# A change to a kernel

A Trainium2 kernel in raw Bass for eight cores. Each change is traced through the code before it is run; then its result is given, and at the end why.

## The inputs

From the reference program:

~~~python
kernel_name = 'mk_adaln_d1_jaxref_1024_43c8be'
def setup_inputs(seed: int = 0):
    np.random.seed(seed)
    _w = jnp.asarray
    def _L0_attn_setup():
        import jax, jax.numpy as jnp
        import numpy as np
        D_MODEL, N_HEADS, N_KV, HEAD_DIM, D_LAT = (1024, 8, 2, 128, 32)
        N_REP = N_HEADS // N_KV
        B, T = (2, 2048)
        key = jax.random.key(seed)
        ks = jax.random.split(key, 8)
        s = lambda fan_in: 1.0 / np.sqrt(fan_in)
        return {'x': jax.random.normal(ks[0], (B, T, D_MODEL), jnp.float32), 'wq': jax.random.normal(ks[1], (D_MODEL, N_HEADS * HEAD_DIM), jnp.float32) * s(D_MODEL), 'wk_down': jax.random.normal(ks[2], (D_MODEL, N_KV * D_LAT), jnp.float32) * s(D_MODEL), 'wv_down': jax.random.normal(ks[3], (D_MODEL, N_KV * D_LAT), jnp.float32) * s(D_MODEL), 'wk_up': jax.random.normal(ks[4], (D_LAT, HEAD_DIM), jnp.float32) * s(D_LAT), 'wv_up': jax.random.normal(ks[5], (D_LAT, HEAD_DIM), jnp.float32) * s(D_LAT), 'wo': jax.random.normal(ks[6], (N_HEADS * HEAD_DIM, D_MODEL), jnp.float32) * s(N_HEADS * HEAD_DIM)}
    _L0_attn_in = _L0_attn_setup()
    def _L0_ffn_setup():
        import jax, jax.numpy as jnp
        import numpy as np
        TOP_K = 2
        key = jax.random.key(seed)
        ks = jax.random.split(key, 8)
        B, T, D, H, E = (2, 2048, 1024, 512, 8)
        s = 1.0 / np.sqrt(D)
        return {'x': jax.random.normal(ks[0], (B, T, D), dtype=jnp.float32), 'W_g': jax.random.normal(ks[1], (D, E), dtype=jnp.float32) * s, 'W_gate': jax.random.normal(ks[2], (E, D, H), dtype=jnp.float32) * s, 'W_up': jax.random.normal(ks[3], (E, D, H), dtype=jnp.float32) * s, 'W_down': jax.random.normal(ks[4], (E, H, D), dtype=jnp.float32) * (1.0 / np.sqrt(H)), 'W_shared_gate': jax.random.normal(ks[5], (D, H), dtype=jnp.float32) * s, 'W_shared_up': jax.random.normal(ks[6], (D, H), dtype=jnp.float32) * s, 'W_shared_down': jax.random.normal(ks[7], (H, D), dtype=jnp.float32) * (1.0 / np.sqrt(H))}
    _L0_ffn_in = _L0_ffn_setup()
    _L0_c = _w((lambda *s: np.random.randn(*s).astype(np.float32) * 0.05)(8, 1024))
    _L0_wmod = _w((lambda *s: np.random.randn(*s).astype(np.float32) * 0.05)(1024, 6 * 1024) * (1024 ** -0.5))
    _d = {
        "L0_attn_x": _L0_attn_in["x"],
        "L0_attn_wq": _L0_attn_in["wq"],
        "L0_attn_wk_down": _L0_attn_in["wk_down"],
        "L0_attn_wv_down": _L0_attn_in["wv_down"],
        "L0_attn_wk_up": _L0_attn_in["wk_up"],
        "L0_attn_wv_up": _L0_attn_in["wv_up"],
        "L0_attn_wo": _L0_attn_in["wo"],
        "L0_ffn_W_g": _L0_ffn_in["W_g"],
        "L0_ffn_W_gate": _L0_ffn_in["W_gate"],
        "L0_ffn_W_up": _L0_ffn_in["W_up"],
        "L0_ffn_W_down": _L0_ffn_in["W_down"],
        "L0_ffn_W_shared_gate": _L0_ffn_in["W_shared_gate"],
        "L0_ffn_W_shared_up": _L0_ffn_in["W_shared_up"],
        "L0_ffn_W_shared_down": _L0_ffn_in["W_shared_down"],
        "L0_c": _L0_c,
        "L0_wmod": _L0_wmod,
    }
    _x0 = _d["L0_attn_x"]
    _d["L0_attn_x"] = jax.random.normal(jax.random.fold_in(jax.random.key(seed), 1), (8, 2048, 1024), dtype=_x0.dtype)
    del _x0
    return _d
~~~

## The kernel

This version passes the check below. Parts that the changes do not touch are left out, as marked.

~~~python
import numpy as np
import ml_dtypes
from contextlib import ExitStack
import concourse.bass as bass
import concourse.mybir as mybir
from concourse.bass_utils import run_bass_kernel_spmd
F32 = mybir.dt.float32
BF16 = mybir.dt.bfloat16
AX = mybir.AxisListType.X
ALU = mybir.AluOpType
ACT = mybir.ActivationFunctionType
T = 2048
D = 1024
NQT = T // 128
NDC = D // 128
LAT = 32
E = 8
# ... lines 18 to 24 left out
NT = T // 128
NR = 39
NV = 6
NX = 4
UNITS = [(c, p, j) for c in range(4) for p in range(4) for j in range(4 * c + 4)]
UNO = {u: n for n, u in enumerate(UNITS)}
NU = len(UNITS)
def units_to(c):
    return sum(4 * (4 * b + 4) for b in range(c))
# ... lines 34 to 40 left out
def held(region):
    s = region // 6
    return (E if s == 0 else s - 1), region % 6
# ... lines 44 to 48 left out
def prep_project(c):
    s = [("pj", c, 4, k) for k in range(4)] + [("k2", c)]
    s += [("pj", c, 0, k) for k in range(4)] + [("pj", c, 1, k) for k in range(4)] + [("kn", c)]
    s += [("pj", c, 2, k) for k in range(4)] + [("pj", c, 3, k) for k in range(4)] + [("q2", c)]
# ... lines 53 to 59 stand in the diff
    for step in range(2 * len(tiles) + 5):
        for n, i in enumerate(tiles):
            k = step - 2 * n
            if 0 <= k < 5:
                s += post(i)[k]
    return s
# ... lines 66 to 73 left out
def weave(main, extra):
    s, k = [], 0
    for n, x in enumerate(main):
        s.append(x)
        is_open = x[0] == "pj" and x[3] < 3
        while k < len(extra) * (n + 1) // len(main) and not (is_open and extra[k][0] in ("mr", "wo")):
            s.append(extra[k])
            k += 1
    return s + extra[k:]
def with_weights(s, w):
# ... lines 84 to 90 stand in the diff
        s.append(("u", u))
# ... lines 92 to 110 left out
def merge_early(units, first, n, second):
    heads = []
    for x in units:
        if x[0] == "u":
            heads.append([x])
        else:
# ... lines 117 to 140 stand in the diff
    if t + 1 < NT + NR:
# ... lines 142 to 146 left out
def schedule():
# ... lines 148 to 150 left out
    for dc in range(NDC + 1):
# ... lines 152 to 157 left out
    rows = [[("mr", m, 0), ("mr", m, 1)] for m in range(6)]
# ... lines 159 to 167 left out
    f = weave(prep_turn(3) + prep_project(3), sums[5] + rows[5])
# ... lines 169 to 205 stand in the diff
        if (t - NT) % 2:
# ... lines 207 to 210 left out
def banks(sched):
    rings = ((0, 1, 2, 3, 4, 5, 6, 7), (6, 7), (2, 3))
    phase, n, at = 0, 0, {}
# ... lines 214 to 225 left out
def build_program():
# ... lines 227 to 237 left out
    dwdown = nc.dram_tensor("w_down", [E, HE, D], F32, kind="ExternalInput")
# ... lines 239 to 243 left out
    d_h2 = nc.dram_tensor("h2_rows", [T, D], BF16, kind="Internal")
    dy = nc.dram_tensor("y", [T + 128, D], F32, kind="ExternalOutput")
# ... lines 246 to 265 left out
    with ctx:
        def sb(name, shape, dt):
            return nc.alloc_sbuf_tensor(name, shape, dt)
        def sem(name):
            return ctx.enter_context(nc.semaphore(name))
        base, _top = nc.bump_sbuf(220800)
        def at(name, shape, dt, off):
            return nc.alloc_sbuf_tensor_at(name, shape, dt, offset=base + off)
# ... lines 274 to 280 left out
        def every_fourth(rows, dc):
            o = 512 * (dc // 4)
            return rows[:, o:o + 512].rearrange("p (a u) -> p u a", u=4)[:, dc % 4, :]
# ... lines 284 to 290 stand in the diff
        q_aug = high("q_aug", [128, 2, 2 * D], BF16, 0)
# ... lines 292 to 297 left out
        xTr = [high("xTr%d" % k, [128, NDC, 128], BF16, 4, 2048 * k) for k in range(2)]
# ... lines 299 to 309 left out
        ca_col = high("ca_col", [128, 8], F32, 9, 4032)
# ... lines 311 to 317 stand in the diff
        rsg = high("rsg", [128, 512], F32, 12, 2048)
# ... lines 319 to 322 left out
        xw = [high("xw%d" % k, [128, D], F32, 18 + k) for k in range(NX)]
# ... lines 324 to 326 left out
        wg_bf = high("wg_bf", [128, NDC, 8], BF16, 23, 2560)
# ... lines 328 to 335 stand in the diff
        r_v = high("r_v", [128, NT, E], F32, 23, 1536)
        r_slot = high("r_slot", [128, NT, E], F32, 23, 1536)
# ... lines 338 to 340 left out
        identb = at("identb", [128, 128], BF16, 198656)
        iota = at("iota", [128, 128], BF16, 198912)
        tri = at("tri", [128, 128], BF16, 199168)
        onesb = at("onesb", [128, 128], BF16, 199424)
        lane_c = at("lane_c", [128, 6], F32, 199680)
# ... lines 346 to 349 left out
        xg = at("xg", [128, 2, D], BF16, 200448)
# ... lines 351 to 354 left out
        yb = at("yb", [128, 2, D], F32, 212736)
        r_m = high("r_m", [128, NT], F32, 8, 0)
        r_n = high("r_n", [128, NT], F32, 8, 64)
        r_w = high("r_w", [128, 2, NT], F32, 8, 128)
        r_res = high("r_res", [128, 2, NT], F32, 8, 256)
        r_hi = high("r_hi", [128, 3, 2 * NT], BF16, 8, 384)
        r_cnt = high("r_cnt", [128, 4, E], F32, 8, 576)
# ... lines 362 to 364 left out
        r_rf = high("r_rf", [128, 2 * NT], F32, 8, 1088)
        r_tf = high("r_tf", [128, 2 * NT], F32, 8, 1216)
# ... lines 367 to 370 left out
        r_pad = high("r_pad", [128, NR], F32, 8, 3008)
# ... lines 372 to 379 stand in the diff
        rr = at("rr", [128, 512], F32, 210688)
        sp = [ctx.enter_context(nc.psum_tensor("sp%d" % i, [128, 2, 512], F32)) for i in range(2)]
        ps = [sp[i // 2][:, i % 2, :] for i in range(4)]
        ps += [ctx.enter_context(nc.psum_tensor("ps%d" % i, [128, 512], F32))[:, :] for i in range(4, 8)]
        psb = [p.bitcast(BF16) for p in ps]
        d_const, d_id, d_c = sem("d_const"), sem("d_id"), sem("d_c")
        d_x = [sem("d_x%d" % k) for k in range(NXR)]
        d_mod = [sem("d_mod%d" % k) for k in range(8)]
        d_wup, d_kd, d_kv = sem("d_wup"), sem("d_kd"), sem("d_kv")
        d_wq = [sem("d_wq%d" % k) for k in range(8)]
# ... lines 390 to 392 left out
        d_x1 = [sem("d_x1%d" % k) for k in range(NX)]
        d_h2w = [sem("d_h2w%d" % k) for k in range(2)]
        d_hg = [sem("d_hg%d" % k) for k in range(4)]
        d_yl = [sem("d_yl%d" % k) for k in range(4)]
        d_y = [sem("d_y%d" % k) for k in range(4)]
# ... lines 398 to 405 left out
        p_s, p_pv, p_out = sem("p_s"), sem("p_pv"), sem("p_out")
        p_xr, p_rt, p_rank, p_map = sem("p_xr"), sem("p_rt"), sem("p_rank"), sem("p_map")
        p_xt, p_g, p_u, p_at, p_dn = sem("p_xt"), sem("p_g"), sem("p_u"), sem("p_at"), sem("p_dn")
        v_self, v_init = sem("v_self"), sem("v_init")
        p_row, v_row = sem("p_row"), sem("v_row")
        v_macc, v_mod, v_wup, v_wo = sem("v_macc"), sem("v_mod"), sem("v_wup"), sem("v_wo")
        v_st, v_hT, v_proj = sem("v_st"), sem("v_hT"), sem("v_proj")
        v_k2, v_knm, v_q2, v_kvb = sem("v_k2"), sem("v_knm"), sem("v_q2"), sem("v_kvb")
# ... lines 414 to 428 stand in the diff
            c, o = lo // 512, 512 * (dc % 4) + lo % 512
# ... lines 430 to 437 left out
        with nc.Block() as block:
            @block.sync
            def _(sync):
# ... lines 441 to 460 left out
                def load_x(i):
                    if i == 0:
                        sync.wait_ge(p_wo, 4)
                    if i >= NX:
                        sync.wait_ge(d_x1[i % NX], 16 * (i // NX))
# ... lines 466 to 500 stand in the diff
                        load_mod(n)
# ... lines 502 to 517 left out
                for dch in range(2):
                    sync.wait_ge(d_sc[dch], 16 * NR)
            @block.gpsimd
            def _(gpsimd):
                gpsimd.dma_start(out=wk_in[:], in_=dwkd.ap().rearrange("(p k) n -> p k n", k=8)).then_inc(d_kd, 16)
                gpsimd.dma_start(out=wv_bf[:], in_=dwvd.ap().rearrange("(p k) n -> p k n", k=8)).then_inc(d_kv, 16)
# ... lines 524 to 530 stand in the diff
                def factors(c):
# ... lines 532 to 551 left out
                def fetch(region, e, q):
# ... lines 553 to 556 left out
                    else:
                        side = 2
                        rows = dwdown[e].rearrange("(c p) n -> p c n", p=128)[:, 2 * (q % 2):2 * (q % 2) + 2, :]
                        dst = w_region(region).rearrange("p (c n) -> p c n", c=2)
                    done = d_ws if e == E else d_w7 if e == 7 else d_wm[side]
                    gpsimd.dma_start(out=dst, in_=rows).then_inc(done, 16)
# ... lines 563 to 571 stand in the diff
                            gpsimd.wait_ge(*n1_done(k))
# ... lines 573 to 591 stand in the diff
                        gpsimd.wait_ge(v_tab, 1)
                    elif k in (12, 13):
                        gpsimd.wait_ge(g_wsd, 8)
                        gpsimd.wait_ge(v_row, 8)
                    elif k == 15:
                        gpsimd.wait_ge(p_wup, 1)
                    elif k == 16:
# ... lines 599 to 609 stand in the diff
# ... lines 610 to 612 left out
# ... lines 613 to 625 stand in the diff
                        gpsimd.wait_ge(v_tab, 1)
                        for k in range(2):
                            gpsimd.wait_ge(d_h2w[k], 16 * (NT // 2))
                    gpsimd.wait_ge(p_xt, t - 1)
# ... lines 630 to 632 left out
                dy_half = dy.ap().rearrange("t (h c) -> (t h) c", h=2)
# ... lines 634 to 641 stand in the diff
# ... lines 642 to 646 left out
# ... lines 647 to 653 stand in the diff
# ... lines 654 to 658 left out
                    elif kind == "n1":
# ... lines 660 to 667 stand in the diff
                        add_routed(n)
            @block.tensor
            def _(pe):
                freed = {}
                def claim(b):
                    if b in freed:
                        pe.wait_ge(*freed.pop(b))
# ... lines 675 to 683 left out
                def wq_transpose(dc):
                    pe.wait_ge(d_wq[dc], 16)
                    b = XB[("wqt", dc)]
# ... lines 687 to 693 stand in the diff
# ... lines 694 to 829 left out
                def router_transpose(i):
                    pe.wait_ge(v_h2, i + 1)
                    b = XB[("xr", i)]
                    claim(b)
                    for dc in range(NDC):
# ... lines 835 to 843 stand in the diff
                        t = pe.matmul(ps[b][:, 0:8], xTr[i % 2][:, dc, :], wg_bf[:, dc, :],
                                      start=(dc == 0), stop=(dc == NDC - 1))
                    t.then_inc(p_rt, 1)
                    freed[b] = (v_lg, i + 1)
                def rank():
                    pe.wait_ge(v_top, 1)
                    claim(3)
                    cols = r_sx[:].rearrange("p a b -> p (a b)")
                    end = E * (NT + 1)
                    pe.matmul(ps[3][:, 0:end], onesb[:], cols[:, 0:end], start=True, stop=False)
                    for n in range(2, NT + 1):
                        pe.matmul(ps[3][:, E * n:end], onesb[:], cols[:, E:E + end - E * n],
# ... lines 856 to 878 stand in the diff
                    claim(4)
                    for dc in range(NDC):
                        m = pe.transpose(psb[4][:, 128 * dc:128 * (dc + 1)], every_fourth(rows, dc), identb[:])
                    m.then_inc(p_xt, 1)
# ... lines 883 to 952 left out
                for item in SCHED:
# ... lines 954 to 984 left out
                    elif kind == "rt":
# ... lines 986 to 993 stand in the diff
# ... lines 994 to 1001 left out
            def _(vec):
                done = [0]
                def then(inst):
                    done[0] += 1
                    inst.then_inc(v_self, 1)
                    vec.wait_ge(v_self, done[0])
# ... lines 1008 to 1151 left out
                def router_copy(i):
                    vec.wait_ge(p_xr, i + 1)
                    if i == 0:
                        vec.wait_ge(p_proj, 24)
                    if i >= 2:
                        vec.wait_ge(p_rt, i - 1)
                    vec.tensor_copy(xTr[i % 2][:].rearrange("p a b -> p (a b)"), psb[XB[("xr", i)]]).then_inc(v_xr, 1)
                def logits(i):
                    vec.wait_ge(p_rt, i + 1)
                    vec.tensor_copy(lg[:, i, :], ps[XB[("rt", i)]][:, 0:8]).then_inc(v_lg, 1)
                def per_tile(v):
                    return v[:, :, None].to_broadcast([128, NT, E])
                def top_sub():
                    vec.wait_ge(v_lg, NT)
                    vec.wait_ge(v_h2, NT)
# ... lines 1167 to 1200 stand in the diff
                                           iota[:, None, 0:16].to_broadcast([128, E, 16]), ALU.is_gt))
                    then(vec.reduce_sum(tiles, r_gt[:], axis=AX))
                    then(vec.tensor_tensor(r_lt[:], iota[:, None, 0:E].to_broadcast([128, E, E]),
                                           iota[:, 0:E, None].to_broadcast([128, E, E]), ALU.is_lt))
# ... lines 1205 to 1213 stand in the diff
                    then(vec.tensor_copy(r_si[:], r_sl[:]))
                    then(vec.tensor_scalar(r_ri[:], r_si[:], 127, None, ALU.bitwise_and))
# ... lines 1216 to 1239 stand in the diff
                    then(vec.tensor_scalar(r_pad[:], r_mp[:, 2, :], lane_c[:, 2:3], lane_c[:, 1:2],
# ... lines 1241 to 1255 left out
                def gated(t):
# ... lines 1257 to 1260 left out
                    vec.tensor_tensor(act_s[:], ps[1][:, :], silu_s[:], ALU.mult).then_inc(v_act, 1)
# ... lines 1262 to 1278 stand in the diff
                                                     gbv[:, cols], ALU.mult, ALU.mult).then_inc(v_y, 1)
# ... lines 1280 to 1288 left out
                for item in SCHED:
# ... lines 1290 to 1316 left out
                    elif kind == "stat":
# ... lines 1318 to 1333 stand in the diff
                        gated(n)
# ... lines 1335 to 1337 left out
            def _(act):
# ... lines 1339 to 1408 left out
                def factors(c, p):
                    n = 4 * c + p
                    act.wait_ge(p_pv, UNO[(c, p, 4 * c + 3)] + 1)
# ... lines 1412 to 1415 left out
                    act.activation(rr[64:128, :], rl[64:128, :], ACT.Exp, scale=-1.0).then_inc(a_rd, 1)
# ... lines 1417 to 1430 stand in the diff
                    act.wait_ge(p_at, t + 1)
                    if t >= 2:
                        act.wait_ge(p_dn, 2 * (t - 1))
                    act.copy(actT[:, t % 2, :, :].rearrange("p a b -> p (a b)"), psb[5][:, 0:512]).then_inc(a_aT, 1)
# ... lines 1435 to 1441 left out
                for item in SCHED:
# ... lines 1443 to 1455 left out
                    elif kind == "u":
# ... lines 1457 to 1466 stand in the diff
                        x_copy(n)
# ... lines 1468 to 1503 left out
~~~

## The check

Each version is built for the chip and then run in the instruction-level simulator with its race detector on. The run must end, and the outputs must be finite and agree with the reference within bounds. A version can fail by a data race, a semaphore race, a deadlock, NaN or inf, wrong values, a read of memory that it has not written, or a refusal by the build. The simulator fills memory that was never written with NaN and refuses most reads of bytes that still belong to an earlier tile.

## Change 1, to the kernel above

~~~diff
--- before.py
+++ after.py
@@ -53,7 +53,7 @@
     s += [("pj", c, 5, k) for k in range(4)] + [("qn", c)]
     return s
 def post(i):
-    ahead = [("ldx", i + 2)] if i + 2 < NT else []
+    ahead = [("ldx", i + 2)] if i + 2 < 14 else []
     return [ahead + [("out", i, 0), ("out", i, 1)], [("stat", i)], [("n", i)], [("xr", i)], [("rt", i)]]
 def post_run(tiles):
     s = []
@@ -84,7 +84,7 @@
     return spread(s, w) if w else s
 LOW, UPP = 0, 24
 def loads(pages, half):
-    return [("w", half + k) for k in pages if held(half + k) not in ((E, 4), (E, 5))]
+    return [("w", half, k) for k in pages if half or held(k) not in ((E, 4), (E, 5))]
 def attention(c):
     s = []
     for u in range(units_to(c), units_to(c + 1)):
@@ -117,24 +117,39 @@
             heads[-1].append(x)
     cut = sum(len(h) for h in heads[:n])
     return merge(units[:cut], first) + merge(units[cut:], second)
-SLOT = {t: t % 4 if t < 12 else t % 2 for t in range(NT)}
-EARLIER = {t: [b for b in range(t) if SLOT[b] == SLOT[t]] for t in range(NT)}
-USES = [sum(SLOT[t] == k for t in range(NT)) for k in range(4)]
-def shared_tile(t):
+ORDER = (0, 1, 2, 12, 3, 13, 4, 14, 5, 15, 6, 7, 8, 9, 10, 11)
+KEPT = 12
+H_AT = [((2, 3, 0, 1)[t % 4] if t < 8 else t % 2) for t in range(NT)]
+H_PREV = [[b for b in range(t) if H_AT[b] == H_AT[t]] for t in range(NT)]
+LOADED = [t for t in range(NT) if ORDER[t] < KEPT]
+Y_AT = dict(zip(LOADED, (0, 1, 2, 0, 1, 2, 0, 1, 2, 0, 1, 0)))
+Y_PREV = {t: [b for b in LOADED if b < t and Y_AT[b] == Y_AT[t]] for t in LOADED}
+Y_USES = [sum(Y_AT[t] == k for t in LOADED) for k in range(3)]
+PLACE = {2: 10, 10: 2, 8: 11, 11: 8}
+def shared_tile(t, rest, sort):
     s = [("g", t)]
     if t:
         s.append(("at", t - 1))
+    if t < 4:
+        s += [("out", 12 + t, 0), ("out", 12 + t, 1), ("stat", 12 + t)]
     s.append(("u2", t))
+    if t < 4:
+        s.append(("n", 12 + t))
+    s += sort[:1]
     if t + 1 < NT:
         s.append(("xt", t + 1))
+    if 1 <= t < 5:
+        s.append(("xr", 11 + t))
+    s += sort[1:2]
     if t:
         s.append(("dn", t - 1))
+    if 1 <= t < 5:
+        s.append(("rt", 11 + t))
+    s += sort[2:] + rest
     if t + 3 < NT:
         s.append(("lh", t + 3))
-    if 2 < t + 2 < 14:
+    if t + 2 in Y_AT:
         s.append(("ly", t + 2))
-    if t in (13, 14):
-        s.append(("ly", t + 1))
     return s
 def routed_tile(t):
     s = [("g", t), ("at", t - 1), ("u2", t)]
@@ -169,37 +184,24 @@
     f = with_weights(f, loads((12, 13, 14, 15), LOW) + loads((20, 21), LOW))
     f += [("ldx", 0), ("ldx", 1)] + with_weights(post_run(range(0, 3)), loads((22, 23), LOW) + loads((6, 14), UPP))
     s += merge(attention(2), f)
-    f = with_weights(post_run(range(3, 12)), loads(range(8), LOW) + loads((0,), UPP))
+    f = with_weights(post_run(range(3, 12)), loads(range(8), LOW))
     w = [("lws", 0), ("lws", 1)]
     for n in range(8):
         w += [("wsd", n)] + ([("lws", n + 2)] if n < 6 else [])
-    f = weave(f, w) + loads((12, 13), UPP)
+    f = weave(f, w) + loads((12, 13), UPP) + [("ldx", 14), ("ldx", 15)]
+    f += [("lh", 0), ("lh", 1), ("ly", 0), ("ly", 1)]
     s += merge(attention(3), f)
-    s += [("pv", NU - 2), ("pv", NU - 1), ("nz", 3, 3), ("tail", 0)]
-    s += [("lh", 0), ("lh", 1), ("lh", 2), ("ly", 0), ("ly", 1), ("ly", 2)]
-    rest = {n: [] for n in range(-1, NT)}
-    for n, i in enumerate(range(12, 16)):
-        for k in range(5):
-            rest[n - 1 + (k + 1) // 2 if k else n - 1] += post(i)[k]
-    s += rest[-1]
-    s.append(("xt", 0))
-    early = loads((20, 21, 22, 4, 5), UPP)
-    late = loads((7, 9, 10, 11, 18, 19, 8, 23, 1, 2, 3), UPP)
+    s += [("pv", NU - 2), ("pv", NU - 1), ("nz", 3, 3), ("tail", 0), ("xt", 0)]
+    s += [("lh", 2), ("ly", 2)] + loads((9, 1, 3), UPP)
+    rest = {3: loads((7, 10, 11), UPP), 5: loads((0, 18), UPP), 6: loads((19,), UPP), 8: loads((20,), UPP),
+            11: loads((21,), UPP), 13: [("s_f", 0)] + loads((4, 5, 22), UPP)}
+    sort = {4: [("none", 0), ("none", 0), ("s_a", 0)], 5: [("s_b", 0)], 6: [("s_b", 1)],
+            7: [("s_d", 0), ("s_c", 0), ("s_d", 1)], 8: [("s_d", 2)],
+            9: [("hot", 0)], 10: [("hot", 1), ("map", 0)], 11: [("hot", 2), ("map", 1)], 12: [("hot", 3), ("map", 2)],
+            13: [("none", 0), ("map", 3)]}
     for t in range(NT):
-        s += shared_tile(t)
-        s += rest[t]
-        if t == 4:
-            s += [("s_a", 0), ("s_b", 0)] + early
-        if t == 5:
-            s += [("s_c", 0), ("s_d", 0)]
-        if t == 7:
-            s.append(("s_e", 0))
-        if t == 8:
-            s.append(("s_f", 0))
-        if t >= 8:
-            s += late[:2]
-            del late[:2]
-    s += [("gat", NT), ("gat", NT + 1), ("xt", NT), ("gat", NT + 2)]
+        s += shared_tile(t, rest.get(t, []), sort.get(t, []))
+    s += [("gat", NT), ("gat", NT + 1)] + loads((8, 23, 2), UPP) + [("xt", NT), ("gat", NT + 2)]
     last = [("w7", q) for q in range(6)]
     for t in range(NT, NT + NR):
         s += routed_tile(t)
@@ -284,7 +286,7 @@
         def low(name, shape, dt, page, off=0):
             return at(name, shape, dt, 4096 * (LOW + page) + off)
         def high(name, shape, dt, page, off=0):
-            return at(name, shape, dt, 4096 * (UPP + page) + off)
+            return at(name, shape, dt, 4096 * (UPP + PLACE.get(page, page)) + off)
         wm = low("wm", [128, 8, D], F32, 0)
         xr = low("xr", [128, NXR, D], F32, 8)
         hT = low("hT", [128, 8, 2 * D], BF16, 16)
@@ -311,7 +313,7 @@
         knm = high("knm", [8, 2, 4], F32, 9, 4064)
         wqT = high("wqT", [128, 2, 8, 128], BF16, 10)
         wo_pk = high("wo_pk", [128, 2, D], BF16, 10)
-        wq_in = high("wq_in", [128, 4, 2 * D], BF16, 11)
+        wq_in = [high("wq_in%d" % k, [128, 2 * D], BF16, 11 + k) for k in range(4)]
         q2 = high("q2", [128, 4, 512], BF16, 11)
         lnt = high("lnt", [128, D], F32, 11)
         wsd_in = [high("wsd_in%d" % k, [128, 512], F32, 12 + k) for k in range(2)]
@@ -328,8 +330,8 @@
         st_bn = high("st_bn", [128, 2, 2, 6], F32, 23, 2688)
         st_mv = high("st_mv", [128, NT, 2], F32, 23, 2784)
         st_l = high("st_l", [128, NQT, 4], F32, 23, 3040)
-        r_map = [high("r_map%d" % k, [128, 8, NV, NR], BF16, pg) for k, pg in enumerate((7, 9, 10, 11))]
-        r_col = [high("r_col%d" % k, [128, NT, 128], BF16, 18 + k) for k in range(2)]
+        r_map = [high("r_map%d" % k, [128, 8, NV, NR], BF16, 4 + k) for k in range(2)]
+        r_col = [high("r_col%d" % k, [128, 8, 128], BF16, 22, 2048 * k) for k in range(2)]
         r_p = high("r_p", [128, NT, E], F32, 23)
         r_s1 = high("r_s1", [128, NT, E], F32, 23, 512)
         r_s2 = high("r_s2", [128, NT, E], F32, 23, 1024)
@@ -372,8 +374,8 @@
         r_ex = high("r_ex", [128, 3, NR], F32, 8, 3168)
         nb = at("nb", [128, 4, D], BF16, 212736)
         pT = at("pT", [128, 4, 2, 512], BF16, 200448)
-        h_rows = [xg[:, 0, :], xg[:, 1, :]] + [high("h_rows%d" % k, [128, D], BF16, 1, 2048 * (k - 2))[:, :] for k in (2, 3)]
-        y_rows = [yb[:, 0, :], yb[:, 1, :]] + [high("y_rows%d" % k, [128, D], F32, k)[:, :] for k in (2, 3)]
+        h_rows = [xg[:, 0, :], xg[:, 1, :]] + [high("h_rows%d" % k, [128, D], BF16, 0, 2048 * (k - 2))[:, :] for k in (2, 3)]
+        y_rows = [yb[:, 0, :], yb[:, 1, :], high("y_rows2", [128, D], F32, 2)[:, :]]
         nln = at("nln", [8, 512], F32, 208640)
         bbf = at("bbf", [8, 512], BF16, 210688)
         rl = at("rl", [128, 512], F32, 208640)
@@ -414,15 +416,20 @@
         v_z, v_x1, v_xr, v_h2 = sem("v_z"), sem("v_x1"), sem("v_xr"), sem("v_h2")
         v_mv, v_ln, v_lg = sem("v_mv"), sem("v_ln"), sem("v_lg")
         v_sub, v_top, v_hot, v_tab = sem("v_sub"), sem("v_top"), sem("v_hot"), sem("v_tab")
+        v_slot, v_col = sem("v_slot"), sem("v_col")
         v_act, v_y = sem("v_act"), sem("v_y")
         a_c, a_n1, a_hT = sem("a_c"), sem("a_n1"), sem("a_hT")
         a_wqT, a_wq, a_proj, a_bd = sem("a_wqT"), sem("a_wq"), sem("a_proj"), sem("a_bd")
         a_exp, a_ln, a_rd, a_rexp, a_silu = sem("a_exp"), sem("a_ln"), sem("a_rd"), sem("a_rexp"), sem("a_silu")
-        a_xt, a_aT, a_hot = sem("a_xt"), sem("a_aT"), sem("a_hot")
+        a_xt, a_aT, a_hot, a_xr = sem("a_xt"), sem("a_aT"), sem("a_hot"), sem("a_xr")
         g_rs1, g_rstd, g_n1 = sem("g_rs1"), sem("g_rstd"), sem("g_n1")
         g_wsd, g_part = sem("g_wsd"), sem("g_part")
         SCHED = schedule()
         XB = banks(SCHED)
+        def y_place(t):
+            return xw[ORDER[t] % NX][:, :] if ORDER[t] >= KEPT else y_rows[Y_AT[t]]
+        def xr_done(i):
+            return (v_xr, i + 1) if i < KEPT else (a_xr, i - KEPT + 1)
         def n1_done(i):
             return (a_n1, i + 1) if i < 4 else (g_n1, i - 3)
         def hT_at(dc, lo, w):
@@ -466,35 +473,38 @@
                         sync.wait_ge(v_ln, i - NX + 1)
                     sync.dma_start(out=xw[i % NX][:], in_=dx[128 * i:128 * (i + 1), :]).then_inc(d_xw[i % NX], 16)
                 def store_x1(i):
+                    if i >= KEPT:
+                        return
                     sync.wait_ge(v_x1, 2 * (i + 1))
                     sync.dma_start(out=dy[128 * i:128 * (i + 1), :], in_=xw[i % NX][:]).then_inc(d_x1[i % NX], 16)
                 def store_h2(i):
                     sync.wait_ge(v_h2, i + 1)
                     sync.dma_start(out=d_h2[128 * i:128 * (i + 1), :], in_=h2o[:, i % 2, :]).then_inc(d_h2w[i % 2], 16)
                 def load_h2(t):
-                    k = SLOT[t]
-                    if EARLIER[t]:
-                        sync.wait_ge(p_xt, EARLIER[t][-1] + 1)
+                    k, i = H_AT[t], ORDER[t]
+                    if H_PREV[t]:
+                        sync.wait_ge(p_xt, H_PREV[t][-1] + 1)
                     elif k < 2:
                         sync.wait_ge(p_pv, NU)
                     else:
-                        sync.wait_ge(p_s, NU)
-                    sync.wait_ge(d_h2w[t % 2], 16 * (t // 2 + 1))
-                    sync.dma_start(out=h_rows[k], in_=d_h2[128 * t:128 * (t + 1), :]).then_inc(d_hg[k], 16)
+                        sync.wait_ge(p_s, units_to(3))
+                    sync.wait_ge(d_h2w[i % 2], 16 * (i // 2 + 1))
+                    sync.dma_start(out=h_rows[k], in_=d_h2[128 * i:128 * (i + 1), :]).then_inc(d_hg[k], 16)
                 def load_y(t):
-                    k = SLOT[t]
-                    if EARLIER[t]:
-                        sync.wait_ge(d_y[k], 16 * len(EARLIER[t]))
+                    k, i = Y_AT[t], ORDER[t]
+                    if Y_PREV[t]:
+                        sync.wait_ge(d_y[k], 16 * len(Y_PREV[t]))
                     elif k < 2:
                         sync.wait_ge(p_tr, 16)
                     else:
                         sync.wait_ge(p_pv, NU)
-                    sync.wait_ge(d_x1[t % NX], 16 * (t // NX + 1))
-                    sync.dma_start(out=y_rows[k], in_=dy[128 * t:128 * (t + 1), :]).then_inc(d_yl[k], 16)
+                    sync.wait_ge(d_x1[i % NX], 16 * (i // NX + 1))
+                    sync.dma_start(out=y_rows[k], in_=dy[128 * i:128 * (i + 1), :]).then_inc(d_yl[k], 16)
                 def store_y(t):
-                    k = SLOT[t]
+                    i = ORDER[t]
                     sync.wait_ge(v_y, 2 * (t + 1))
-                    sync.dma_start(out=dy[128 * t:128 * (t + 1), :], in_=y_rows[k]).then_inc(d_y[k], 16)
+                    sync.dma_start(out=dy[128 * i:128 * (i + 1), :], in_=y_place(t)
+                                   ).then_inc(d_x1[i % NX] if i >= KEPT else d_y[Y_AT[t]], 16)
                 for item in SCHED:
                     kind, n = item[0], item[1]
                     if kind == "ml":
@@ -524,7 +534,7 @@
                 gpsimd.dma_start(out=wg_bf[:].rearrange("p (h u) n -> p h u n", h=2), in_=dwg.ap().rearrange("(h p u) n -> p h u n", h=2, u=4)).then_inc(d_kv, 16)
                 wq_k = dwq.ap().rearrange("(p k) n -> k p n", k=8)
                 for dc in range(NDC):
-                    gpsimd.dma_start(out=wq_in[:, dc // 2, D * (dc % 2):D * (dc % 2 + 1)], in_=wq_k[dc]).then_inc(d_wq[dc], 16)
+                    gpsimd.dma_start(out=wq_in[dc // 2][:, D * (dc % 2):D * (dc % 2 + 1)], in_=wq_k[dc]).then_inc(d_wq[dc], 16)
                 def load_wo(h):
                     gpsimd.dma_start(out=wo_in[:, h // 2, D * (h % 2):D * (h % 2 + 1)],
                                      in_=dwo[128 * h:128 * (h + 1), :]).then_inc(d_wo[h // 4], 16)
@@ -563,9 +573,9 @@
                 def weights_last(q):
                     gpsimd.wait_ge(p_dn, 2 * NT)
                     fetch(q, 7, q)
-                def weights(region):
-                    k = region % 24
-                    if region < UPP:
+                def weights(half, k):
+                    region = UPP + PLACE.get(k, k) if half else k
+                    if half == LOW:
                         if k < 8:
                             gpsimd.wait_ge(v_macc, 48)
                         elif k < 16:
@@ -573,19 +583,19 @@
                         else:
                             gpsimd.wait_ge(p_proj, 6 * ((k - 16) // 2 + 1))
                     elif k == 0:
-                        gpsimd.wait_ge(p_s, units_to(3))
-                    elif k == 1:
-                        gpsimd.wait_ge(p_xt, 12)
-                    elif k in (2, 3):
-                        gpsimd.wait_ge(d_y[k], 16 * USES[k])
-                    elif k in (7, 9, 10, 11, 18, 19):
-                        gpsimd.wait_ge(p_map, 1)
-                    elif k == 4:
-                        gpsimd.wait_ge(p_rt, NT)
-                    elif k == 5:
-                        gpsimd.wait_ge(p_xr, NT)
-                        for b in range(2):
-                            gpsimd.wait_ge(d_h2w[b], 16 * (NT // 2))
+                        gpsimd.wait_ge(p_xt, 6)
+                    elif k in (1, 9):
+                        gpsimd.wait_ge(p_s, NU)
+                    elif k == 2:
+                        gpsimd.wait_ge(d_y[k], 16 * Y_USES[k])
+                    elif k == 3:
+                        gpsimd.wait_ge(p_pv, NU)
+                    elif k in (4, 5, 22):
+                        gpsimd.wait_ge(p_map, 4)
+                    elif k in (7, 10):
+                        gpsimd.wait_ge(p_out, 2 * NT)
+                    elif k == 11:
+                        gpsimd.wait_ge(v_h2, NT)
                     elif k in (6, 14):
                         gpsimd.wait_ge(p_row, 8)
                     elif k in (8, 23):
@@ -599,11 +609,8 @@
                         gpsimd.wait_ge(v_kvb, 1)
                     elif k == 17:
                         gpsimd.wait_ge(p_mod, 2)
-                    elif k in (20, 21):
+                    elif k in (18, 19, 20, 21):
                         gpsimd.wait_ge(d_x1[k - 18], 16 * (NT // NX))
-                        gpsimd.wait_ge(v_ln, NT)
-                    elif k == 22:
-                        gpsimd.wait_ge(v_ln, NT)
                     fetch(region, *held(region))
                 def scale_wsd(n):
                     if n == 0:
@@ -613,13 +620,12 @@
                     cols = slice(512 * (n % 2), 512 * (n % 2 + 1))
                     gpsimd.tensor_tensor(w_of(16 + n, E), wsd_in[n % 2][:], gbv[:, cols],
                                          ALU.mult).then_inc(g_wsd, 1)
-                def weight_parts():
-                    gpsimd.wait_ge(v_hot, 1)
-                    for q in range(4):
-                        hot = r_map[q][:, :, 2, :]
-                        for k in range(3):
-                            part = r_hi[:, k, 8 * q:8 * q + 8, None].to_broadcast([128, 8, NR])
-                            gpsimd.tensor_tensor(r_map[q][:, :, 3 + k, :], hot, part, ALU.mult).then_inc(g_part, 1)
+                def weight_parts(q):
+                    gpsimd.wait_ge(v_hot, q + 1)
+                    hot = r_map[q % 2][:, :, 2, :]
+                    for k in range(3):
+                        part = r_hi[:, k, 8 * q:8 * q + 8, None].to_broadcast([128, 8, NR])
+                        gpsimd.tensor_tensor(r_map[q % 2][:, :, 3 + k, :], hot, part, ALU.mult).then_inc(g_part, 1)
                 def gather(t):
                     r = t - NT
                     if r == 0:
@@ -634,8 +640,10 @@
                 def add_routed(t):
                     r = t - NT
                     if r == 0:
-                        for x in range(4):
-                            gpsimd.wait_ge(d_y[x], 16 * USES[x])
+                        for x in range(3):
+                            gpsimd.wait_ge(d_y[x], 16 * Y_USES[x])
+                        for x in range(NX):
+                            gpsimd.wait_ge(d_x1[x], 16 * (NT // NX))
                     for dch in range(2):
                         cols = slice(512 * dch, 512 * (dch + 1))
                         gpsimd.wait_ge(v_y, 2 * t + dch + 1)
@@ -647,7 +655,7 @@
                 for item in SCHED:
                     kind, n = item[0], item[1]
                     if kind == "w":
-                        weights(n)
+                        weights(n, item[2])
                     elif kind == "w7":
                         weights_last(n)
                     elif kind == "lwo":
@@ -660,8 +668,8 @@
                         normalise1(n)
                     elif kind == "stat":
                         rstd(n)
-                    elif kind == "s_d":
-                        weight_parts()
+                    elif kind == "hot":
+                        weight_parts(n)
                     elif kind == "gat":
                         gather(n)
                     elif kind == "dn" and n >= NT:
@@ -687,7 +695,7 @@
                     claim(b)
                     for h in range(8):
                         t = pe.transpose(psb[b][:, 128 * h:128 * (h + 1)],
-                                         wq_in[:, dc // 2, D * (dc % 2) + 128 * h:D * (dc % 2) + 128 * (h + 1)], identb[:])
+                                         wq_in[dc // 2][:, D * (dc % 2) + 128 * h:D * (dc % 2) + 128 * (h + 1)], identb[:])
                     t.then_inc(p_wqt, 1)
                     freed[b] = (a_wqT, dc + 1)
                 def wq_fold(dc):
@@ -835,9 +843,9 @@
                         m = pe.transpose(psb[b][:, 128 * dc:128 * (dc + 1)],
                                          every_fourth(h2o[:, i % 2, :], dc), identb[:])
                     m.then_inc(p_xr, 1)
-                    freed[b] = (v_xr, i + 1)
+                    freed[b] = xr_done(i)
                 def router(i):
-                    pe.wait_ge(v_xr, i + 1)
+                    pe.wait_ge(*xr_done(i))
                     b = XB[("rt", i)]
                     claim(b)
                     for dc in range(NDC):
@@ -856,23 +864,24 @@
                                   start=False, stop=False, skip_group_check=True)
                     t = pe.matmul(ps[3][:, 0:end], tri[:], cols[:, E:E + end], start=False, stop=True)
                     t.then_inc(p_rank, 1)
-                    freed[3] = (v_hot, 1)
-                def slot_map():
-                    pe.wait_ge(v_hot, 2)
-                    pe.wait_ge(a_hot, 4)
-                    pe.wait_ge(g_part, 12)
-                    claim(2)
-                    for n in range(2 * NT):
-                        t = pe.matmul(ps[2][:, 0:NV * NR], r_col[n // NT][:, n % NT, :],
-                                      r_map[n // 8][:, n % 8, :, :].rearrange("p a b -> p (a b)"),
-                                      start=(n == 0), stop=(n == 2 * NT - 1))
+                    freed[3] = (v_slot, 1)
+                def slot_map(q):
+                    pe.wait_ge(v_col, q + 1)
+                    pe.wait_ge(a_hot, q + 1)
+                    pe.wait_ge(g_part, 3 * (q + 1))
+                    if q == 0:
+                        claim(2)
+                    for n in range(8):
+                        t = pe.matmul(ps[2][:, 0:NV * NR], r_col[q % 2][:, n, :],
+                                      r_map[q % 2][:, n, :, :].rearrange("p a b -> p (a b)"),
+                                      start=(q == 0 and n == 0), stop=(q == 3 and n == 7))
                     t.then_inc(p_map, 1)
                     freed[2] = (v_tab, 1)
                 w_reg, w_place, w_twice = [None, None], [None, None], [None, None]
                 def x_transpose(t):
                     if t < NT:
-                        pe.wait_ge(d_hg[SLOT[t]], 16 * (len(EARLIER[t]) + 1))
-                        rows = h_rows[SLOT[t]]
+                        pe.wait_ge(d_hg[H_AT[t]], 16 * (len(H_PREV[t]) + 1))
+                        rows = h_rows[H_AT[t]]
                     else:
                         pe.wait_ge(d_xg[t % 2], 16 * ((t - NT) // 2 + 1))
                         rows = xg[:, t % 2, :]
@@ -986,8 +995,8 @@
                         router(n)
                     elif kind == "s_c":
                         rank()
-                    elif kind == "s_e":
-                        slot_map()
+                    elif kind == "map":
+                        slot_map(n)
                     elif kind == "xt":
                         x_transpose(n)
                     elif kind == "g":
@@ -1167,34 +1176,34 @@
                     vec.wait_ge(p_out, 2 * NT)
                     then(vec.reduce_max(r_m[:], lg[:], axis=AX))
                     vec.tensor_tensor(r_p[:], lg[:], per_tile(r_m[:]), ALU.subtract).then_inc(v_sub, 1)
-                def top_two():
-                    e8 = r_cnt[:, 3, :]
+                def pick(k):
+                    e8, sel = r_cnt[:, 3, :], (r_s1, r_s2)[k]
+                    then(vec.reduce_max(r_w[:, k, :], r_p[:], axis=AX))
+                    then(vec.tensor_tensor(r_v[:], r_p[:], per_tile(r_w[:, k, :]), ALU.is_ge))
+                    then(vec.tensor_tensor(r_v[:], r_v[:], e8[:, None, :].to_broadcast([128, NT, E]), ALU.mult))
+                    then(vec.tensor_reduce(r_n[:], r_v[:], AX, ALU.min))
+                    then(vec.tensor_tensor(sel[:], r_v[:], per_tile(r_n[:]), ALU.is_equal))
+                def top_one():
                     vec.memset(r_sx[:], 0.0)
-                    then(vec.tensor_scalar_add(e8, iota[:, 0:E], -float(E)))
+                    then(vec.tensor_scalar_add(r_cnt[:, 3, :], iota[:, 0:E], -float(E)))
                     vec.wait_ge(a_rexp, 1)
                     then(vec.reduce_sum(r_m[:], r_p[:], axis=AX))
                     then(vec.reciprocal(r_m[:], r_m[:]))
                     then(vec.tensor_tensor(r_p[:], r_p[:], per_tile(r_m[:]), ALU.mult))
-                    for k, sel in enumerate((r_s1, r_s2)):
-                        then(vec.reduce_max(r_w[:, k, :], r_p[:], axis=AX))
-                        then(vec.tensor_tensor(r_v[:], r_p[:], per_tile(r_w[:, k, :]), ALU.is_ge))
-                        then(vec.tensor_tensor(r_v[:], r_v[:], e8[:, None, :].to_broadcast([128, NT, E]), ALU.mult))
-                        then(vec.tensor_reduce(r_n[:], r_v[:], AX, ALU.min))
-                        then(vec.tensor_tensor(sel[:], r_v[:], per_tile(r_n[:]), ALU.is_equal))
-                        if k == 0:
-                            then(vec.scalar_tensor_tensor(r_p[:], sel[:], -2.0, r_p[:], ALU.mult, ALU.add))
+                    pick(0)
+                def top_two():
+                    then(vec.scalar_tensor_tensor(r_p[:], r_s1[:], -2.0, r_p[:], ALU.mult, ALU.add))
+                    pick(1)
                     vec.tensor_tensor(r_sx[:, 1:NT + 1, :], r_s1[:], r_s2[:], ALU.add).then_inc(v_top, 1)
-                def one_hots():
-                    vec.wait_ge(p_pv, NU)
-                    for x in range(2):
-                        vec.wait_ge(d_x1[x], 16 * (NT // NX))
-                    tiles, first, last = r_cnt[:, 0, :], r_cnt[:, 1, :], r_cnt[:, 2, :]
+                def split_weights():
                     wf, rf = r_w[:].rearrange("p a b -> p (a b)"), r_res[:].rearrange("p a b -> p (a b)")
                     then(vec.tensor_copy(r_hi[:, 0, :], wf))
                     then(vec.tensor_tensor(rf, wf, r_hi[:, 0, :], ALU.subtract))
                     then(vec.tensor_copy(r_hi[:, 1, :], rf))
                     then(vec.tensor_tensor(rf, rf, r_hi[:, 1, :], ALU.subtract))
                     then(vec.tensor_copy(r_hi[:, 2, :], rf))
+                def expert_starts():
+                    tiles, first, last = r_cnt[:, 0, :], r_cnt[:, 1, :], r_cnt[:, 2, :]
                     vec.wait_ge(p_rank, 1)
                     then(vec.tensor_scalar_mul(tiles, ps[3][:, E * NT:E * (NT + 1)], 1.0 / 128))
                     then(vec.tensor_tensor(r_gt[:], tiles[:, :, None].to_broadcast([128, E, 16]),
@@ -1205,9 +1214,12 @@
                     then(vec.tensor_tensor(r_lt[:], r_lt[:], tiles[:, None, :].to_broadcast([128, E, E]), ALU.mult))
                     then(vec.reduce_sum(first, r_lt[:], axis=AX))
                     then(vec.tensor_tensor(last, first, tiles, ALU.add))
-                    then(vec.scalar_tensor_tensor(r_slot[:], first[:, None, :].to_broadcast([128, NT, E]), 128.0,
-                                                  ps[3][:, 0:E * NT].rearrange("p (a b) -> p a b", b=E),
-                                                  ALU.mult, ALU.add))
+                def token_slots():
+                    first = r_cnt[:, 1, :]
+                    vec.scalar_tensor_tensor(r_slot[:], first[:, None, :].to_broadcast([128, NT, E]), 128.0,
+                                             ps[3][:, 0:E * NT].rearrange("p (a b) -> p a b", b=E),
+                                             ALU.mult, ALU.add).then_inc(v_slot, 1)
+                    vec.wait_ge(v_slot, 1)
                     for k, sel in enumerate((r_s1, r_s2)):
                         then(vec.tensor_tensor(sel[:], sel[:], r_slot[:], ALU.mult))
                         then(vec.reduce_sum(r_sl[:, NT * k:NT * (k + 1)], sel[:], axis=AX))
@@ -1216,24 +1228,26 @@
                     then(vec.tensor_copy(r_rf[:], r_ri[:]))
                     then(vec.tensor_scalar(r_ri[:], r_si[:], 7, None, ALU.logical_shift_right))
                     then(vec.tensor_copy(r_tf[:], r_ri[:]))
-                    for q in range(4):
-                        m = vec.tensor_tensor(r_map[q][:, :, 2, :],
-                                              r_tf[:, 8 * q:8 * q + 8, None].to_broadcast([128, 8, NR]),
-                                              iota[:, None, 0:NR].to_broadcast([128, 8, NR]), ALU.is_equal)
-                    m.then_inc(v_hot, 1)
-                    vec.wait_ge(v_hot, 1)
-                    for q in range(4):
-                        vec.tensor_tensor(r_map[q][:, :, 1, :], r_map[q][:, :, 2, :],
-                                          iota[:, 8 * (q % 2):8 * (q % 2) + 8, None].to_broadcast([128, 8, NR]),
-                                          ALU.mult)
-                    for k in range(2):
-                        m = vec.tensor_tensor(r_col[k][:],
-                                              r_rf[:, NT * k:NT * (k + 1), None].to_broadcast([128, NT, 128]),
-                                              iota[:, None, :].to_broadcast([128, NT, 128]), ALU.is_equal)
-                    m.then_inc(v_hot, 1)
+                def one_hots(q):
+                    b, part = q % 2, slice(8 * q, 8 * q + 8)
+                    if q == 0:
+                        vec.wait_ge(p_rt, NT)
+                        vec.wait_ge(p_xr, NT)
+                        for x in range(2):
+                            vec.wait_ge(d_h2w[x], 16 * (NT // 2))
+                    elif q >= 2:
+                        vec.wait_ge(p_map, q - 1)
+                    vec.tensor_tensor(r_map[b][:, :, 2, :], r_tf[:, part, None].to_broadcast([128, 8, NR]),
+                                      iota[:, None, 0:NR].to_broadcast([128, 8, NR]), ALU.is_equal).then_inc(v_hot, 1)
+                    vec.tensor_tensor(r_col[b][:], r_rf[:, part, None].to_broadcast([128, 8, 128]),
+                                      iota[:, None, :].to_broadcast([128, 8, 128]), ALU.is_equal)
+                    vec.wait_ge(v_hot, q + 1)
+                    vec.tensor_tensor(r_map[b][:, :, 1, :], r_map[b][:, :, 2, :],
+                                      iota[:, 8 * b:8 * b + 8, None].to_broadcast([128, 8, NR]),
+                                      ALU.mult).then_inc(v_col, 1)
                 def slot_tables():
                     last = r_cnt[:, 2, :]
-                    vec.wait_ge(p_map, 1)
+                    vec.wait_ge(p_map, 4)
                     then(vec.tensor_copy(r_mp[:].rearrange("p a b -> p (a b)"), ps[2][:, 0:NV * NR]))
                     then(vec.scalar_tensor_tensor(r_tok[:], r_mp[:, 1, :], 128.0, r_mp[:, 0, :], ALU.mult, ALU.add))
                     vec.tensor_copy(idx_g[:], r_tok[:])
@@ -1262,17 +1276,18 @@
                 def down(t):
                     r = t - NT
                     if r < 0:
-                        vec.wait_ge(d_yl[SLOT[t]], 16 * (len(EARLIER[t]) + 1))
+                        if t in Y_AT:
+                            vec.wait_ge(d_yl[Y_AT[t]], 16 * (len(Y_PREV[t]) + 1))
                     elif r < 2:
                         vec.wait_ge(v_tab, 1)
-                        vec.wait_ge(d_y[r], 16 * USES[r])
+                        vec.wait_ge(d_y[r], 16 * Y_USES[r])
                     for dch in range(2):
                         cols = slice(512 * dch, 512 * (dch + 1))
                         if r > 1:
                             vec.wait_ge(d_sc[dch], 16 * (r - 1))
                         vec.wait_ge(p_dn, 2 * t + dch + 1)
                         if t < NT:
-                            row = y_rows[SLOT[t]][:, cols]
+                            row = y_place(t)[:, cols]
                             vec.tensor_tensor(row, row, ps[6 + dch][:, :], ALU.add).then_inc(v_y, 1)
                         else:
                             vec.scalar_tensor_tensor(yb[:, t % 2, cols], ps[6 + dch][:, :], w_slot[:, r:r + 1],
@@ -1318,16 +1333,18 @@
                         stat(n)
                     elif kind == "n":
                         normalise(n)
-                    elif kind == "xr":
+                    elif kind == "xr" and n < KEPT:
                         router_copy(n)
                     elif kind == "rt":
                         logits(n)
                     elif kind == "s_a":
                         top_sub()
                     elif kind == "s_b":
-                        top_two()
+                        (top_one, top_two)[n]()
                     elif kind == "s_d":
-                        one_hots()
+                        (split_weights, expert_starts, token_slots)[n]()
+                    elif kind == "hot":
+                        one_hots(n)
                     elif kind == "s_f":
                         slot_tables()
                     elif kind == "u2":
@@ -1417,14 +1434,19 @@
                 def top_exp():
                     act.wait_ge(v_sub, 1)
                     act.activation(r_p[:], r_p[:], ACT.Exp).then_inc(a_rexp, 1)
-                def hot_rows():
-                    act.wait_ge(v_hot, 1)
-                    for q in range(4):
-                        act.activation(r_map[q][:, :, 0, :], r_map[q][:, :, 2, :], ACT.Copy,
-                                       scale=lane_c[:, 0:1]).then_inc(a_hot, 1)
+                def router_copy(i):
+                    act.wait_ge(p_xr, i + 1)
+                    act.wait_ge(p_rt, i - 1)
+                    act.copy(xTr[i % 2][:].rearrange("p a b -> p (a b)"), psb[XB[("xr", i)]]).then_inc(a_xr, 1)
+                def hot_rows(q):
+                    act.wait_ge(v_hot, q + 1)
+                    act.activation(r_map[q % 2][:, :, 0, :], r_map[q % 2][:, :, 2, :], ACT.Copy,
+                                   scale=lane_c[:, 0:1]).then_inc(a_hot, 1)
                 def x_copy(t):
                     act.wait_ge(p_xt, t + 1)
-                    if t >= 2:
+                    if t < 2:
+                        act.wait_ge(p_pv, NU)
+                    else:
                         act.wait_ge(p_u, t - 1)
                     act.copy(xT[t % 2][:].rearrange("p a b -> p (a b)"), psb[4]).then_inc(a_xt, 1)
                 def act_copy(t):
@@ -1457,10 +1479,12 @@
                         exponent(n)
                     elif kind == "nz":
                         factors(n, item[2])
-                    elif kind == "s_b":
+                    elif kind == "xr" and n >= KEPT:
+                        router_copy(n)
+                    elif kind == "s_b" and n == 0:
                         top_exp()
-                    elif kind == "s_d":
-                        hot_rows()
+                    elif kind == "hot":
+                        hot_rows(n)
                     elif kind == "at":
                         act_copy(n)
                     elif kind == "xt":
~~~

### Trace

1. The hunks in order.
- `post`: the `ldx` bound is now 14.
- `loads`: emits `("w", half, k)`; the filter applies to LOW only.
- Tables: ORDER, KEPT, H_AT, H_PREV, Y_AT, Y_PREV, Y_USES and PLACE replace SLOT, EARLIER and USES.
- `shared_tile`: `out`/`stat`/`n`/`xr`/`rt` of rows 12–15 move inside it, as do the sort pieces; the `ly` condition changes.
- `schedule`: `ldx` 14/15, `lh` 0/1 and `ly` 0/1 go into attention(3); `lh` 2 and `ly` 2 come after the tail; new load lists.
- Memory: PLACE swaps upper pages 2/10 and 8/11; `wq_in` is split; `r_map` moves to pages 4/5, `r_col` to 22, `h_rows` 2/3 to page 0, and `y_rows` drops to three.
- Semaphores v_slot, v_col and a_xr are new.
- sync: store_x1, load_h2, load_y and store_y follow the new tables. gpsimd: new page waits, `weight_parts(q)`.
- tensor: `slot_map(q)` in four parts. vector: split sort functions, `down`. scalar: `router_copy`, `hot_rows(q)`, `x_copy`.

2. `loads`. `held(region)` gives expert E only for regions 0–5, so the filtered (E,4) and (E,5) are LOW pages; skipping the filter for UPP changes nothing. The old upper lists shown hold 0–14 less 15–17, plus 18–23. The new ones, (6,14), (12,13), (9,1,3), (7,10,11), (0,18), 19, 20, 21, (4,5,22), (8,23,2), give the same set, once each. Closed.

3. PLACE. `wq_in` was 16 KiB over pages 11–14; four 4 KiB tensors land on 8, 12, 13, 14. `q2` and `lnt` are 4 KiB and fit one page. `weights` maps k by the same PLACE, so its wait follows the named tenant. Whether a left-out tensor spans page 2, 8 or 10 cannot be read.

4. H ring. H_AT is 2,3,0,1,2,3,0,1, then 0,1 alternating. `lh` 0 and 1 write page 0, which is `q_aug` index 0 (8 KiB over pages 0–1, two halves), and wait `p_s` ≥ units_to(3). `lh` 4 waits `p_xt` ≥ 1; `lh` 8 has H_PREV [2, 6] and waits `p_xt` ≥ 7. The last users of slots 2 and 3 are t=4 and 5, so page 0's wait `p_xt` ≥ 6 is right. `gather(16)` waits `p_xt` ≥ 15, after position 14. Closed.

5. `lh` 3 reads row tile 12, because ORDER[3] = 12. It waits `d_h2w[0]` ≥ 16·7 = 112, and `("n", 12)` precedes it in `shared_tile(0)`. Which item triggers `store_h2` on sync is left out, so this cannot be settled beyond that.

6. Kept rows. Rows 12–15 sit in `xw[0..3]`. `store_x1` returns for them, so each `d_x1[k]` gets three stores (48), then the `store_y` of positions 3, 5, 7 and 9 brings it to 64 = 16·(NT // NX). Pages 18–21 wait for 64 and are loaded in tiles 5, 6, 8 and 11; the `dn` of those positions falls in tiles 4, 6, 8 and 10. No cycle appears.

7. Y ring, counted. LOADED is 0,1,2,4,6,8,10,11,12,13,14,15: twelve entries. Slots are 0,1,2,0,1,2,0,1,2,0,1,0; Y_USES = [5, 4, 3]. Slot 2 serves positions 2, 8 and 12. The expected `d_yl[2]` values are 16, 32 and 48, as `vec.wait_ge(d_yl[Y_AT[t]], 16 * (len(Y_PREV[t]) + 1))` asks.

8. Is each `ly` emitted once? The schedule has `("ly", 0), ("ly", 1)` at the end of `f`, then `[("lh", 2), ("ly", 2)]` after the tail. Now `shared_tile(0)`: `if t + 2 in Y_AT:` asks whether 2 is a key. It is, since ORDER[2] = 2 < 12. So `("ly", 2)` is appended a second time. The removed line was `if 2 < t + 2 < 14`, which excluded t=0. For t=1, position 3 is no key; t=2 gives 4, t=4 gives 6, t=13 gives 15, each once. For `lh`, `t + 3` starts at 3, so only `ly` 2 doubles.

9. What the second `load_y(2)` does. Y_PREV[2] is empty and k=2, so it waits `p_pv` ≥ NU and `d_x1[2]` ≥ 16. Both were met by the first call, and neither mentions the first load. It issues a second DMA from `dy[256:384]` into `y_rows[2]`, with another 16 on `d_yl[2]`. The sync waits shown between them concern row 12's h2 store and `lh` 3. None is on `d_yl[2]`. Could the shared sync queue order the two writes? The Trainium skill's DMA page says that two DMAs through the same engine are not ordered in their writes, and that only the completion semaphore gives order. By the shared queue alone, two writes of the same 4 KiB per partition are therefore unordered.

10. The counts that follow. `down(2)` waits `d_yl[2]` ≥ 16, which one load's 16 meets. `down(2)` then writes `row` in place. `load_y(8)` waits for `d_y[2]` ≥ 16. `down(8)` waits for 32, already reached by the doubled load of position 2, so that wait does not cover load 8. Likewise `down(12)` waits for 48, one load early. The dispatch line for `ly` on sync is left out; `load_y` takes only the position, and nothing printed removes duplicates.

11. Sort pieces. `s_a` comes in tile 4 after `rt` 15. `one_hots(0)` waits `p_rt`, `p_xr` and both `d_h2w` before it overwrites pages 4/5; `one_hots(2)` waits `p_map` ≥ 1 before reusing buffer 0. `slot_map(q)` waits `v_col`, `a_hot` ≥ q+1 and `g_part` ≥ 3(q+1), which covers planes 0–5. `r_map` is 8·6·39·2 = 3744 bytes, within a page; two `r_col` of 2048 fill page 22. Accumulation starts once (q=0, n=0) and stops at q=3, n=7. Closed.

12. Scalar `router_copy`: PSUM to SBUF on ScalarE is legal, and tensor waits `a_xr` through `xr_done`. For i=12 it waits `p_rt` ≥ 11, after router 10 read the same `xTr[0]`. Closed.

13. Weighing. The doubled `ly` 2 follows from the printed schedule on every run. Its first consequence is two DMA writes of `y_rows[2]` that the shared queue alone does not order; the early pass of `down(8)`'s wait comes later. The expected failure is a data race on that page, with a semaphore race on `d_yl[2]` the next most likely report.

Verdict before the run: it fails with a data race (chance of passing: 5 in 100).

### Result

The version deadlocked.

~~~text
DeadlockException: Deadlock detected!
simulate(): machine quiescent with 5 timeline(s) still parked — deadlock:
  Core 0: SP waits for an instruction of its own.
  Core 0: SP is stuck at I-499 (EventSemaphore, just before kernel.py:502): d_y0 (Sem152) is 48 and must be >= 64. SP I-503 (DMACopy, kernel.py:506) would add 16, but comes 4 instructions after this wait, on the same engine; 1 more instruction would add to it.
  Core 0: PL is stuck at I-762 (EventSemaphore, just after kernel.py:636): d_y0 (Sem152) is 48 and must be >= 80. SP I-503 (DMACopy, kernel.py:506) would add 16, but comes 4 instructions after I-499, where SP is stuck; 1 more instruction would add to it.
  Core 0: DVE is stuck at I-10256 (EventSemaphore, just before kernel.py:1291): d_yl0 (Sem148) is 64 and must be >= 80. SP I-501 (DMACopy, kernel.py:502) would add 16, but comes 2 instructions after I-499, where SP is stuck.
  Core 0: PE is stuck at I-5037 (EventSemaphore, just before kernel.py:899): v_y (Sem216) is 30 and must be >= 31. DVE I-10258 (TensorTensor, kernel.py:1291) would add 1, but comes 2 instructions after I-10256, where DVE is stuck; 79 more instructions would add to it.
  Core 0: ACT is stuck at I-11548 (EventSemaphore, just before kernel.py:1463): p_g (Sem183) is 18 and must be >= 19. PE I-5103 (Matmult, kernel.py:899) would add 1, but comes 43 instructions after I-5037, where PE is stuck; 36 more instructions would add to it.
~~~

## Why change 1 failed

Another version passed the same check. Against the failing version:

~~~diff
--- before.py
+++ after.py
@@ -148,8 +148,9 @@
     s += sort[2:] + rest
     if t + 3 < NT:
         s.append(("lh", t + 3))
-    if t + 2 in Y_AT:
-        s.append(("ly", t + 2))
+    for b in LOADED[2:]:
+        if t == max([b - 2] + [e + 1 for e in Y_PREV[b]]):
+            s.append(("ly", b))
     return s
 def routed_tile(t):
     s = [("g", t), ("at", t - 1), ("u2", t)]
@@ -192,7 +193,7 @@
     f += [("lh", 0), ("lh", 1), ("ly", 0), ("ly", 1)]
     s += merge(attention(3), f)
     s += [("pv", NU - 2), ("pv", NU - 1), ("nz", 3, 3), ("tail", 0), ("xt", 0)]
-    s += [("lh", 2), ("ly", 2)] + loads((9, 1, 3), UPP)
+    s += [("lh", 2)] + loads((9, 1, 3), UPP)
     rest = {3: loads((7, 10, 11), UPP), 5: loads((0, 18), UPP), 6: loads((19,), UPP), 8: loads((20,), UPP),
             11: loads((21,), UPP), 13: [("s_f", 0)] + loads((4, 5, 22), UPP)}
     sort = {4: [("none", 0), ("none", 0), ("s_a", 0)], 5: [("s_b", 0)], 6: [("s_b", 1)],
~~~

`Y_AT` gives slot 0 to positions 0, 4, 10, 13 and 15, so `Y_PREV[15]` holds four positions. `load_y(15)` therefore waits `d_y[k]` for 16·4 = 64, which needs the stores of positions 0, 4, 10 and 13.

The changed `if t + 2 in Y_AT:` emits `("ly", 15)` in `shared_tile(13)`. That tile contains only `("dn", 12)`; `("dn", 13)`, whose result `store_y(13)` sends, comes in `shared_tile(14)`. SP thus meets the wait before its own store of position 13.

`d_y0` stands at 48 (positions 0, 4, 10). SP I-503, a DMA at `store_y`'s line that would add to `d_y0` first, is `store_y(13)` and sits four instructions behind the wait. Position 15 never arrives, so DVE lacks `d_yl0` 80 (it is 64), and PE and ACT stall behind it. Pool waits for 16·5 = 80.

The deciding rule, from the code and message: an engine cannot pass a wait that only its own later instruction meets.

The first hunk cures it. `max([b - 2] + [e + 1 for e in Y_PREV[b]])` gives max(13, 14) = 14 for position 15, after `dn` 13; every other position keeps `b - 2`. The old code emitted `ly` 15 at t = 14 through `if t in (13, 14):`.

On a chip the wait is equally unsatisfiable and would hang (not run).

The trace in hindsight. Step 7 went wrong by omission. It formed Y_USES = [5, 4, 3] but followed only slot 2, the slot with the doubled load. Slot 0 ends with positions 13 and 15, two apart, against a prefetch distance of two. Step 8 then passed "t=13 gives 15, each once", checking the count of emissions and not whether `dn` 13 came earlier. The printed `s.append(("dn", t - 1))` and the removed `if t in (13, 14):` showed it. Step 6's "No cycle appears" held for the kept rows only.

The doubled `("ly", 2)` of steps 8 to 10 is real in the schedule. The message names no race, and step 13 staked the verdict on one and did not see the deadlock, which was certain. The Trainium skill's DMA page leaves two such writes unordered by the shared queue alone. The passing version lacks it: the second hunk drops the `("ly", 2)` after the tail, leaving the one at t = 0.

To carry over. When a buffer ring changes its reuse distance, list for each slot the position whose store frees it, and check that the store stands earlier in the same engine's stream than the load waiting for it, the last entries included.
